# Graph network with three attention layers and one neighbour-aggregation layer

A Trainium2 kernel in Tile, and a series of changes to it. Each change is traced through the code, then its result is given.

The kernel runs attention layers `L0`, `L2` and `L3`, with `sage` between the first two, and normalizes rows after each. In `unit8`, one of eight `UNITS` walks over the NT source tiles: a step makes weights `t` and selectors `y`, multiplies values into `po`, and a delayed `den` multiplies the pieces in `sden` and `sm` into `pd`, from which the denominators come. `wide_rows` supplies a unit's row buffer from a rotating `ring`, unless `first_rows` already holds one, while background jobs and `aside` jobs run one per step. The tensor engine keeps program order; elsewhere data dependencies follow code order, and a new tile waits for the release of the older tile in its slot.

## The inputs

The reference program's inputs, by name, type and shape:

~~~text
x: float32 [3327, 512]
adj: int32 [3327, 3327]
L0_gnn_W: float32 [8, 512, 64]
L0_gnn_a: float32 [8, 128]
L1_gnn_W_nb: float32 [512, 512]
L1_gnn_b_nb: float32 [512]
L1_gnn_W_line: float32 [512, 512]
L1_gnn_b_line: float32 [512]
L2_gnn_W: float32 [512, 512]
L2_gnn_a: float32 [1, 8, 128]
L3_gnn_W: float32 [512, 512]
L3_gnn_a: float32 [256, 1]
~~~

## The kernel

This version passes the check below. Parts that the changes do not touch are left out, as marked.

~~~python
from contextlib import ExitStack
import concourse.bass as bass
import concourse.tile as tile
from concourse import mybir
from concourse._compat import with_exitstack
F32 = mybir.dt.float32
F32R = mybir.dt.float32r
BF = mybir.dt.bfloat16
F8 = mybir.dt.float8e4
I32 = mybir.dt.int32
AF = mybir.ActivationFunctionType
ALU = mybir.AluOpType
AX = mybir.AxisListType
PSUM = bass.MemoryType.PSUM
DRAM = bass.MemoryType.DRAM
P = 128
LN_EPS = 1e-5
ALPHA = 0.2
NEIGHBOURS = 64.0
RCLAMP = 82.0
STEP = float(2 ** 40)
def _row_pieces(n):
    return [(0, n)] if n % 16 == 0 else [(0, n // 16 * 16), (n // 16 * 16, n)]
# ... lines 24 to 34 left out
):
    nc = tc.nc
    N, F = x.shape
    NT = (N + P - 1) // P
    NP = NT * P
    LAST = N - (NT - 1) * P
    FC = F // P
    NS = F // P
    HALF = NT // 2
    FW = F // 2
    assert F == 512 and NT % 2 == 0 and N < NP and NT < 32
    IW = HALF * P
    NA = (HALF + 1) // 2
    WA, WB = NA * P, IW - NA * P
    CUTS = ((0, WA // 2), (WA // 2, WA), (WA, WA + WB // 2), (WA + WB // 2, IW))
    assert WA // 2 <= 512
    PIECES = (0, 48, 72, 32)
    QUADS = [(s, min(4, HALF - s)) for s in range(0, HALF, 4)]
    ctx.enter_context(tc.manual_schedule(engines={mybir.EngineType.PE}))
    const = ctx.enter_context(tc.tile_pool(name="const", bufs=1))
    dram = ctx.enter_context(tc.tile_pool(name="dram", bufs=1, space=DRAM))
    qp = ctx.enter_context(tc.tile_pool(name="q", bufs=2, space=PSUM))
    ident = const.tile([P, P], F32, name="ident")
# ... lines 58 to 60 left out
    upto = const.tile([P, P], BF, name="upto")
# ... lines 62 to 64 left out
    below = const.tile([P, P], BF, name="below")
# ... lines 66 to 70 left out
    onecol = const.tile([P, 63], BF, name="onecol")
    nc.gpsimd.memset(onecol, 0.0)
    nc.gpsimd.memset(onecol[:, 31:32], 1.0)
    below0 = const.tile([P, 1], F32, name="below0")
    nc.gpsimd.memset(below0, -200.0)
    eps = const.tile([P, 1], F32, name="eps")
    nc.gpsimd.memset(eps, LN_EPS)
    valid = const.tile([P, 1], F32, name="valid")
# ... lines 79 to 81 left out
    c1 = const.tile([P, 2, 16], F32, name="c1")
    c1w = const.tile([P, 2, 2, 4], F32, name="c1w")
# ... lines 84 to 91 left out
    wa = {li: const.tile([P, FC, 2 * H], F32, name=f"wa{li}") for li, H in ((2, 8), (3, 4))}
    xsum = const.tile([P, FC, NT], F32, name="xsum")
    rec = const.tile([P, NT, 8], F32, name="rec")
    ctd = dram.tile([NT + 1, NP], BF, name="ctd")
    hd = dram.tile([NP, F], F32, name="hd")
    xid = dram.tile([NP, F], F32, name="xid")
    x2 = dram.tile([NP, F], F32, name="x2")
    x3 = dram.tile([NP, F], F32, name="x3")
    md = dram.tile([NP, NP], F8, name="md")
    mask_at = []
    def load_tile(dst, src, t, eng):
        if src.shape[0] == N and t == NT - 1 and LAST < P:
            nc.gpsimd.memset(dst, 0.0)
            for a, z in _row_pieces(LAST):
                eng.dma_start(out=dst[a:z, :], in_=src[t * P + a:t * P + z, :])
        else:
            eng.dma_start(out=dst, in_=src[t * P:(t + 1) * P, :])
    def store_tile(dst, src, t, eng):
        if dst.shape[0] == N and t == NT - 1 and LAST < P:
            for a, z in _row_pieces(LAST):
# ... lines 112 to 114 left out
    def load_w(pool, src, name, eng=None):
        t = pool.tile([P, FC, src.shape[1]], F32, name=name)
        (eng or nc.scalar).dma_start(out=t, in_=src.rearrange("(c p) m -> p c m", p=P))
        return t
    def load_wide(t, src, eng):
        for e in range(2):
            eng.dma_start(out=t[:, :, e, :FW], in_=src[:, e * FW:(e + 1) * FW].rearrange("(c p) m -> p c m", p=P))
    def norm_rows(pool, ys, t0):
        n = len(ys)
        st = pool.tile([P, 4, 6], F32, name="st")
        mv = pool.tile([P, 4, 2], F32, name="mv")
        rs = pool.tile([P, 4, 2], F32, name="rs")
# ... lines 127 to 137 left out
    def finish_steps(pool, xin, layer, t0, n, hbufs=6, eng=nc.sync, xbufs=None, xpool=None, ebufs=None, pinned=False):
        H, D = layer.H, layer.D
        ys, xs, steps = [], [], []
        def load():
            for t in range(t0, t0 + n):
                xr = xpool.tile([P, F], F32, name="xr", tag="hb") if xpool else \
                    pool.tile([P, F], F32, name="xr", bufs=xbufs)
                h = pool.tile([P, F], F32, name="h", bufs=hbufs)
                load_tile(h, hd, t, eng)
                ys.append(h)
                load_tile(xr, xin, t, nc.gpsimd)
                xs.append(xr)
        def divide(s):
            h = ys[s]
            ins = nc.vector.tensor_tensor(h.rearrange("p (h d) -> p h d", h=H), h.rearrange("p (h d) -> p h d", h=H),
                                          rec[:, t0 + s, :H].rearrange("p (h e) -> p h e", e=1).to_broadcast([P, H, D]),
                                          op=ALU.mult)
            if pinned and t0 > 2:
                tc.keep_in_program_order(ins)
            if layer.elu:
                e = pool.tile([P, F], F32, name="e", bufs=ebufs)
                ins = nc.scalar.activation(e, h, AF.Exp)
                if pinned and layer.li == 2 and (t0, s) == (2, 0):
                    tc.keep_in_program_order(ins)
                xs.append(e)
        def add(s):
            h, xr = ys[s], xs[s]
            if layer.elu:
                nc.vector.scalar_tensor_tensor(xr, xs[n + s], 1.0, xr, op0=ALU.min, op1=ALU.add)
                nc.vector.scalar_tensor_tensor(h, h, 0.0, xr, op0=ALU.max, op1=ALU.add)
            else:
                nc.vector.tensor_tensor(h, h, xr, op=ALU.add)
        steps.append(load)
        if pinned:
            steps += [lambda s=s: divide(s) for s in range(n)] + [lambda s=s: add(s) for s in range(n)]
        else:
            for s in range(n):
                steps += [lambda s=s: divide(s), lambda s=s: add(s)]
        steps.append(lambda: norm_rows(pool, ys, t0))
        return ys, steps
    def finish(*a):
        ys, steps = finish_steps(*a)
        for f in steps:
            f()
        return ys
    class Layer:
        def __init__(self, li, H, elu):
# ... lines 185 to 187 left out
            self.vd = dram.tile([NP, F], F32, name=f"v{li}")
            self.rd = dram.tile([H, NP], F32, name=f"r{li}")
        def columns(self, pool):
            H, li = self.H, self.li
            self.dc = pool.tile([P, NT, H], F32, name=f"dc{li}")
        def more_columns(self, pool):
            H, li = self.H, self.li
            self.rc = pool.tile([P, NT, H], F32, name="rc")
            self.qc = pool.tile([P, NT, H], F32, name="qc")
            self.sc = pool.tile([P, NT, H], F32, name="sc")
            self.bi = pool.tile([P, NT, H], F32, name="bi")
        def piece_columns(self, pool):
            HS = self.HS
            self.sden = pool.tile([P, NT, 88 * HS], BF, name="sden")
            nc.gpsimd.memset(self.sden, 0.0)
            self.sm = pool.tile([P, NT, 32 * HS], BF, name="sm")
            nc.gpsimd.memset(self.sm, 0.0)
        def project1(self, pool, ps, xt, t, blocks=False):
            xT = pool.tile([P, FC, P], F32, name="xT")
            if blocks:
                tc.keep_in_program_order(nc.vector.transpose(xT, xt))
            else:
                pt = ps.tile([P, FC, P], F32, name="pt")
# ... lines 211 to 215 left out
        def project2(self, pool, bank, wsb, xT, t):
            H, D = self.H, self.D
# ... lines 218 to 222 left out
            vt = pool.tile([P, H, D], F32, name="vt")
# ... lines 224 to 233 left out
        def mean(self, pool, bank, wsb):
            xm = pool.tile([P, FC], F32, name="xm", bufs=1)
            nc.vector.tensor_reduce(xm, xsum, AX.X, ALU.add)
            ms = pool.tile([P, F], F32, name="ms", tag="vt")
# ... lines 238 to 244 left out
        def prepare(self, *args, **kwargs):
            for f in self.prepare_steps(*args, **kwargs):
                f()
        def prepare_steps(self, pool, half, tag="rr", bufs=2, pinned=False):
            H = self.H
# ... lines 250 to 256 left out
            def quad(s0, n):
                t0 = half * HALF + s0
                pr = qp.tile([P, 4 * P], F32, name="pr", tag="q")
                for s in range(n):
                    nc.tensor.transpose(pr[:H, s * P:(s + 1) * P], self.rc[:, t0 + s, :], ident)
                rr = pool.tile([H, 4 * P], F32, name="rr", tag=tag, bufs=bufs)
# ... lines 263 to 272 left out
        def cut(self, pool, half, tag="pc", bufs=1, pinned=False):
            H = self.H
            ts = slice(half * HALF, (half + 1) * HALF)
            qc, dc = self.qc[:, ts, :], self.dc[:, ts, :]
            pc = pool.tile([P, HALF, H, 8], BF, name="pc", tag=tag, bufs=bufs)
            nc.gpsimd.memset(pc, 0.0)
            rest = pool.tile([P, HALF, H], F32, name="rest", bufs=1)
            for c0 in (0, 3):
                if c0:
                    nc.vector.tensor_tensor(dc, dc, qc, op=ALU.mult)
                ins = nc.vector.tensor_copy(pc[:, :, :, c0], dc)
                if pinned:
                    tc.keep_in_program_order(ins)
                nc.vector.tensor_tensor(rest, dc, pc[:, :, :, c0], op=ALU.subtract)
                nc.vector.tensor_copy(pc[:, :, :, c0 + 1], rest)
                nc.vector.tensor_tensor(rest, rest, pc[:, :, :, c0 + 1], op=ALU.subtract)
                nc.vector.tensor_copy(pc[:, :, :, c0 + 2], rest)
            HS = self.HS
            sv = self.sden.rearrange("p t (k x) -> p t k x", k=HS)
            for s_ in range(NS):
                o = PIECES[s_]
                nc.vector.tensor_copy(sv[:, ts, :, o:o + 6], pc[:, :, s_ * HS:(s_ + 1) * HS, :6])
            for k in range(HS):
                m = self.sm[:, ts, 32 * k:32 * k + 32].rearrange("p t (s c) -> p t s c", c=8)
                for c0, f in ((0, -0.5), (3, -1.0)):
                    nc.vector.tensor_scalar(m[:, :, :, c0:c0 + 3], pc[:, :, k::HS, c0:c0 + 3], f, None,
                                            op0=ALU.mult)
        def rows(self, rp, half, s):
            r_ = rp[:, s % 2, :]
            nc.gpsimd.dma_start(out=r_, in_=self.rd[s:s + 1, half * IW:(half + 1) * IW].to_broadcast([P, IW]))
            return [r_]
        def wide_rows(self, ring, u):
            r_ = ring.pop(0)
            ring.append(r_)
            r_ = r_[0].tile([P, 2, IW], F32, name=r_[1])
# ... lines 308 to 314 left out
        def unit(self, pools, half, s, background, aside, final=None, ending=None):
            H, D, HS = self.H, self.D, self.HS
# ... lines 317 to 320 left out
            po = [po_p.tile([P, 512], F32, name=f"po{c}") for c in range(4)]
            if s == 0:
                self.pd = [po_p.tile([P, 512], F32, name=f"pd{c}") for c in range(2)]
                self.seen = set()
            pd, seen = self.pd, self.seen
            def den(j0, ys):
                def go(c, j, k, e, lhsT, rhs, w_, last):
                    kk = 2 * e + (k if HS == 2 else j % 2)
                    nc.tensor.matmul(pd[c][32 * kk:32 * kk + 32, :w_], lhsT, rhs,
                                     start=(kk, c) not in seen, skip_group_check=final is not None,
                                     stop=last and j >= NT - (1 if HS == 2 else 2))
                    seen.add((kk, c))
                def part(c, e):
                    return (c * (WA // 2), WA // 2) if e == 0 else (WA + c * (WB // 2), WB // 2)
                order = [(j, c, k, e) for j in (0, 1) for c in range(2) for k in range(2) for e in range(2)] \
                    if HS == 2 else [(j, c, 0, e) for c in range(2) for j in (0, 1) for e in range(2)]
                if s == (j0 // 2 % NS if HS == 2 else 0):
                    for j, c, k, e in order:
                        a_, w_ = part(c, e)
                        go(c, j0 + j, k, e, self.sm[:, j0 + j, 32 * k:32 * k + 32],
                           mask_at[0](j0 + j, i0 + a_, w_), w_, False)
                o = PIECES[s] - 8 * s
                for j, c, k, e in order:
                    a_, w_ = part(c, e)
                    go(c, j0 + j, k, e, self.sden[:, j0 + j, 88 * k + o:88 * k + o + 32],
                       ys[j][k][:, a_:a_ + w_], w_,
                       s == NS - 1 or final is not None and s > 0)
            def weights(j, k):
                h = heads[k]
                t = tp.tile([P, IW], F32, name="t")
                nc.vector.scalar_tensor_tensor(t, rb[k], self.qc[:, j, h:h + 1],
                                               mask_at[0](j, i0, IW), op0=ALU.max, op1=ALU.mult)
                y = yp.tile([P, IW], F8, name="y")
# ... lines 354 to 357 left out
            for j in range(NT):
                if j % 2 == 0:
                    vj = vp.tile([P, 2, P], F32, name="vj")
# ... lines 361 to 382 left out
            ob = sp.tile([P, IW], F32, name="ob", bufs=1)
# ... lines 384 to 392 left out
            def transposed(s0, n):
                pt = qp.tile([P, 4, P], F32, name="pt", tag="q")
# ... lines 395 to 398 left out
                if HS == 2 and half == 1 and s == NS - 1 and n < 4:
                    hb = vp.tile([P, n, P], F32, name="hb", tag="vj")
                elif HS == 2 and half == 1 and s == NS - 1 and s0 >= 8:
                    hb = sp.tile([P, 4, P], F32, name="hb", tag="db", bufs=1)
                else:
                    hb = sp.tile([P, 4, P], F32, name="hb")
# ... lines 405 to 414 left out
            else:
                for s0, n in QUADS:
                    jobs += [lambda s0=s0, n=n: transposed(s0, n), nothing]
            if s < NS - 1 and not (final and s > 0):
                return jobs
            ss = slice(0, NS) if not final else slice(0, 2) if s == 1 else slice(s, s + 1)
            hs = slice(ss.start * HS, ss.stop * HS)
            r_ = rec[:, t0:t0 + HALF, :H].rearrange("p t (s k) -> p t k s", k=HS)
            rc = self.rc[:, t0:t0 + HALF, :].rearrange("p t (s k) -> p t k s", k=HS)
            db = sp.tile([P, WA], F32, name="db", bufs=1)
            if WB < WA:
                nc.gpsimd.memset(db[64:, WB:], 0.0)
            by_pe = HS == 2 and half == 0 or final and s == NS - 1
            if not by_pe:
                end = half == 1 and s == NS - 1
                for c in range(2):
                    ins = nc.vector.transpose(db[:64, c * (WA // 2):(c + 1) * (WA // 2)], pd[c][:64, :WA // 2])
                    if end and c == 0:
                        tc.keep_in_program_order(ins)
                    nc.vector.transpose(db[64:, c * (WB // 2):(c + 1) * (WB // 2)], pd[c][64:, :WB // 2])
                red = sp.tile([P, WA // 32, 2, NS], F32, name="red", bufs=1)
                dv = db.rearrange("p (b s x) -> p b s x", s=NS, x=8)
                for o in range(2):
                    nc.vector.tensor_reduce(red[:, :, o, :], dv[:, :, :, 3 * o:3 * o + 3], AX.X, ALU.add)
                dd = dram.tile([P, WA // 32, 2 * NS], F32, name=f"dd{self.li}{half}{s}")
                nc.sync.dma_start(out=dd, in_=red.rearrange("p b o s -> p b (o s)"))
                held = []
                def place(pool=sp, tag="red", eng=nc.gpsimd):
                    pes = pool.tile([P, HALF, 2, 2, NS], F32, name="pes", tag=tag, bufs=1)
                    held.append(pes)
                    for kk in range(4):
                        q0, nq = (0, NA) if kk < 2 else (NA, HALF - NA)
                        src = dd[32 * kk:32 * kk + 32, :4 * nq].rearrange("i (q m) x -> m i q x", m=4)
                        for m in range(4):
                            ins = eng.dma_start(out=pes[32 * m:32 * m + 32, q0:q0 + nq, kk % 2]
                                                .rearrange("p q o s -> p q (o s)"), in_=src[m])
                            if end and kk + m == 0:
                                tc.keep_in_program_order(ins)
                nc.vector.tensor_copy(rec[:, t0:t0 + HALF, hs], self.rc[:, t0:t0 + HALF, hs])
                def finish_sums():
                    pes = held[0]
                    if HS == 1:
                        tc.keep_in_program_order(
                            nc.vector.tensor_tensor(pes[:, :, 0], pes[:, :, 0], pes[:, :, 1], op=ALU.add))
                    for k in range(HS):
                        ins = nc.vector.scalar_tensor_tensor(r_[:, :, k, ss], pes[:, :, k, 0, ss], 2.0, r_[:, :, k, ss],
                                                             op0=ALU.mult, op1=ALU.mult)
                        if HS > 1:
                            tc.keep_in_program_order(ins)
                        nc.vector.scalar_tensor_tensor(r_[:, :, k, ss], pes[:, :, k, 1, ss], -2.0, r_[:, :, k, ss],
                                                       op0=ALU.mult, op1=ALU.add)
                    nc.vector.reciprocal(rec[:, t0:t0 + HALF, hs], rec[:, t0:t0 + HALF, hs])
                if end:
                    self.late = [lambda pool: place(pool, "pes", nc.sync), lambda pool: finish_sums()]
                    return jobs
                if final and s > 1:
                    return [nothing, nothing, place, nothing, nothing, nothing, finish_sums] + jobs[2:]
                jobs += [nothing] * max(0, 7 - len(jobs))
                return jobs[:2] + [place] + jobs[2:7] + [finish_sums] + jobs[7:]
            for c in range(2):
                nc.scalar.copy(db[:64, c * (WA // 2):(c + 1) * (WA // 2)], pd[c][:64, :WA // 2])
                (nc.scalar.copy if HS == 2 else nc.vector.tensor_copy)(
                    db[64:, c * (WB // 2):(c + 1) * (WB // 2)], pd[c][64:, :WB // 2])
            held = []
            def sums():
                pe = po[0][:, :2 * HALF * H].rearrange("p (q o h) -> p q o h", q=HALF, o=2) if final else \
                    qp.tile([P, HALF, 2, H], F32, name="pe", tag="q")
                held.append(pe)
                for q in range(HALF):
                    e = int(q >= NA)
# ... lines 485 to 498 left out
            def step(k):
                if k < len(QUADS):
                    take.append(transposed(*QUADS[k]))
# ... lines 502 to 505 left out
        def attention(self, rp, extra=None, aside=(), later=None, final=None, ending=None):
            with tc.tile_pool(name="at_t", bufs=3 * self.HS, reuse_waits="tile") as tp, \
                    tc.tile_pool(name="at_y", bufs=4 * self.HS - (self.li == 0), reuse_waits="tile") as yp, \
                    tc.tile_pool(name="at_v", bufs=4, reuse_waits="tile") as vp, \
                    tc.tile_pool(name="at_s", bufs=2, reuse_waits="tile") as sp, \
                    tc.tile_pool(name="at_po", bufs=1, space=PSUM, reuse_waits="tile") as po_p:
# ... lines 512 to 533 left out
        def section(self, k):
            return self.parity if self.wide else k
        def base(self, k):
            return (k if self.wide else self.half) * IW
    UNITS = [Unit(0, 0, 1, half=0, head=0)] + \
        [Unit(1 + par, n, 3, head=2 * slot + par) for par in range(2) for n, slot in enumerate((1, 2, 3))] + \
        [Unit(3, 0, 1, half=1, head=0)]
    def part(c, e):
        return (c * (WA // 2), WA // 2) if e == 0 else (WA + c * (WB // 2), WB // 2)
    def unit8(self, pools, n, ring, background, aside, ending=None):
        tp, yp, vp, sp, po_p = pools
        u = UNITS[n]
        D = self.D
        rb, self.first_rows = self.first_rows or self.wide_rows(ring, u), None
        po = [po_p.tile([P, 512], F32, name=f"po{c}") for c in range(4)]
        if u.first:
            self.pd = [po_p.tile([P, 512], F32, name=f"pd{c}") for c in range(2)]
# ... lines 551 to 553 left out
        FV = D if u.wide else 2 * D
        def den(j, y):
            def go(c, k, e, lhsT, rhs, w_, last):
                kk = 2 * e + k
                nc.tensor.matmul(pd[c][32 * kk:32 * kk + 32, :w_], lhsT, rhs,
                                 start=(kk, c) not in seen, stop=last and j == NT - 1)
                seen.add((kk, c))
            order = [(c, k, e) for c in range(2) for k in range(2) for e in range(2)]
            if j % u.of == u.pos:
                for c, k, e in order:
                    a_, w_ = part(c, e)
                    x_ = 32 * u.section(k)
                    go(c, k, e, self.sm[:, j, x_:x_ + 32], mask_at[0](j, u.base(k) + a_, w_), w_, False)
            for c, k, e in order:
                a_, w_ = part(c, e)
                x_ = 88 * u.section(k) + PIECES[u.slot] - 8 * u.slot
                go(c, k, e, self.sden[:, j, x_:x_ + 32], y[:, k, a_:a_ + w_], w_, u.last)
# ... lines 571 to 580 left out
        for j in range(NT):
            if j % 2 == 0:
                vj = vp.tile([P, 2, FV], F32, name="vj")
                nc.sync.dma_start(out=vj, in_=self.vd[j * P:(j + 2) * P, f0:f0 + FV].rearrange("(t p) f -> p t f", p=P))
            if j not in made:
                js = (j, j + 1) if not u.wide and j in (0, NT - 2) else (j,)
                for j_ in js:
                    made[j_] = tp.tile([P, 2, IW], F32, name="t"), yp.tile([P, 2, IW], F8, name="y")
# ... lines 589 to 592 left out
            for c, (a_, z) in enumerate(CUTS):
                for k in range(2):
                    x_ = 0 if u.wide else k * D
                    nc.tensor.matmul(po[c][k * D:(k + 1) * D, :z - a_], vj[:, j % 2, x_:x_ + D],
                                     t[:, k, a_:z], start=j == 0, stop=j == NT - 1)
            late.append((j, y))
            while len(late) > 1 + (n == 0 and j < 2):
                den(*late.pop(0))
            if background:
                background.pop(0)()
            if aside:
                aside.pop(0)()
        if ending:
            ending(sp)
        den(*late.pop(0))
        ob = sp.tile([P, IW], F32, name="ob", bufs=1)
        for c, (a_, z) in enumerate(CUTS):
            nc.scalar.copy(ob[:, a_:z], po[c][:, :z - a_])
        end = n == len(UNITS) - 1
        def transposed(s0, n_):
            pt = qp.tile([P, 4, P], F32, name="pt", tag="q")
            for q in range(n_):
                nc.tensor.transpose(pt[:, q, :], ob[:, (s0 + q) * P:(s0 + q + 1) * P], ident)
            if end and n_ < 4:
                hb = vp.tile([P, n_, P], F32, name="hb", tag="vj")
            elif end and s0 >= 8:
                hb = sp.tile([P, 4, P], F32, name="hb", tag="db", bufs=1)
            else:
                hb = sp.tile([P, 4, P], F32, name="hb")
# ... lines 622 to 634 left out
        def by_head(a, k):
            t0 = u.base(k) // P
            return a[:, t0:t0 + HALF, :].rearrange("p t (s k) -> p t k s", k=2)[:, :, u.section(k), slots]
        db = sp.tile([P, WA], F32, name="db", bufs=1)
        if WB < WA:
            nc.gpsimd.memset(db[64:, WB:], 0.0)
        if not end:
# ... lines 642 to 645 left out
            def sums():
                pe = qp.tile([P, HALF, 2, 2 * NS], F32, name="pe", tag="q")
# ... lines 648 to 666 left out
        red = sp.tile([P, WA // 32, 2, NS], F32, name="red", bufs=1)
# ... lines 668 to 670 left out
        dd = dram.tile([P, WA // 32, 2 * NS], F32, name=f"dd{self.li}")
        nc.sync.dma_start(out=dd, in_=red.rearrange("p b o s -> p b (o s)"))
        held = []
        def place(pool):
            pes = pool.tile([P, HALF, 2, 2, NS], F32, name="pes", tag="pes", bufs=1)
            held.append(pes)
            for kk in range(4):
                q0, nq = (0, NA) if kk < 2 else (NA, HALF - NA)
                src = dd[32 * kk:32 * kk + 32, :4 * nq].rearrange("i (q m) x -> m i q x", m=4)
                for m in range(4):
                    ins = nc.sync.dma_start(out=pes[32 * m:32 * m + 32, q0:q0 + nq, kk % 2]
                                            .rearrange("p q o s -> p q (o s)"), in_=src[m])
                    if kk + m == 0:
                        tc.keep_in_program_order(ins)
        for k in range(2):
            nc.vector.tensor_copy(by_head(rec, k), by_head(self.rc, k))
        def finish_sums():
            pes = held[0]
            for k in range(2):
                r_ = by_head(rec, k)
                tc.keep_in_program_order(nc.vector.scalar_tensor_tensor(
                    r_, pes[:, :, k, 0, slots], 2.0, r_, op0=ALU.mult, op1=ALU.mult))
                nc.vector.scalar_tensor_tensor(r_, pes[:, :, k, 1, slots], -2.0, r_, op0=ALU.mult, op1=ALU.add)
                nc.vector.reciprocal(r_, r_)
        self.late = [place, lambda pool: finish_sums()]
        return jobs
    def attention8(self, ring, extra, aside, ending):
        with tc.tile_pool(name="at_t", bufs=3, reuse_waits="tile") as tp, \
                tc.tile_pool(name="at_y", bufs=3, reuse_waits="tile") as yp, \
                tc.tile_pool(name="at_v", bufs=3, reuse_waits="tile") as vp, \
                tc.tile_pool(name="at_s", bufs=2, reuse_waits="tile") as sp, \
                tc.tile_pool(name="at_po", bufs=1, space=PSUM, reuse_waits="tile") as po_p:
            jobs = []
            aside = list(aside)
            for n in range(len(UNITS)):
                jobs += extra(sp, n)
                jobs += unit8(self, (tp, yp, vp, sp, po_p), n, ring, jobs, aside,
                              ending if n == len(UNITS) - 1 else None)
            while jobs:
                jobs.pop(0)()
            for f in aside:
                f()
    def mask_load(pool, t, q, QW, eng):
# ... lines 714 to 716 left out
        raw = pool.tile([P, QW], I32, name="raw")
        for a, z in _row_pieces(n):
            eng.dma_start(out=raw[a:z, :w_], in_=adjT[t * P + a:t * P + z, i0:i0 + w_])
        return raw
    def mask_set(raw, t, q, QW, on_act=False):
        n = P if t < NT - 1 else LAST
        i0 = q * QW
# ... lines 724 to 727 left out
        return nc.vector.tensor_scalar(dst, raw[:n, :w_], 0.0, None, op0=ALU.is_gt, saturate=False)
    def mask_steps(pool, pieces, lag, on_act, pinned, ahead=0):
        held = []
        def step(k):
            if k < len(pieces):
                held.append(mask_load(pool, *pieces[k], nc.scalar if k < ahead else nc.sync))
            if k >= lag:
                ins = mask_set(held[k - lag], *pieces[k - lag], on_act=(k - lag) in on_act)
                if pinned:
                    tc.keep_in_program_order(ins)
                held[k - lag] = None
        return [lambda k=k: step(k) for k in range(len(pieces) + lag)]
    def count_jobs(pool, half):
        jobs = []
        for s0, n in QUADS:
            i0, w_ = (half * HALF + s0) * P, n * P
            held = {}
            def counts(lo, hi, i0=i0, w_=w_, held=held):
                if lo == 0:
                    held["p"] = qp.tile([P, 4 * P], F32, name="pct", tag="q")
# ... lines 748 to 751 left out
            def none(i0=i0, w_=w_, held=held):
                ct = pool.tile([P, 4 * P], BF, name="ct", tag="hb")
                nc.scalar.copy(ct[:, :w_], held["p"][:, :w_])
                pn = qp.tile([P, 4 * P], F32, name="pn", tag="q")
# ... lines 756 to 758 left out
                nb = pool.tile([P, 4 * P], F8, name="nb", tag="hb")
# ... lines 760 to 763 left out
    class MaskTiles:
        FIRST = 3
        def __init__(self):
            self.pools = ExitStack()
            self.tiles = {}
        def start(self):
            self.early = self.pools.enter_context(tc.tile_pool(name="mk_a", bufs=1, side="right", reuse_waits="tile"))
            self.tiles = {j: self.early.tile([P, NP], F8, name=f"mk{j}") for j in range(self.FIRST)}
        def rest(self):
            pool = self.pools.enter_context(tc.tile_pool(name="mk_b", bufs=1, reuse_waits="tile"))
            for j in range(self.FIRST, NT):
                self.tiles[j] = pool.tile([P, NP], F8, name=f"mk{j}")
        def load(self, j, half, eng=nc.sync):
            hs = slice(half * IW, (half + 1) * IW)
            ins = eng.dma_start(out=self.tiles[j][:, hs], in_=md[j * P:(j + 1) * P, hs])
            if eng is nc.sync:
                tc.keep_in_program_order(ins)
        def at(self, j, i, w_):
            return self.tiles[j][:, i:i + w_]
    mask_tiles = MaskTiles()
    def sage(first, first_pool, xin, prev, nxt, wsrc, dst, ring):
        G = 2
        GW = G * P
        blocks = [(b * G, b * GW) for b in range(NT // G)]
        order = [(b, t) for b in range(len(blocks)) for t in range(0, NT, 2)]
        RING, AHEAD, FIRST = 16, 8, 8
        with tc.tile_pool(name="sg_z", bufs=1, reuse_waits="tile") as zp, \
                tc.tile_pool(name="sg_k", bufs=1, reuse_waits="tile") as kpa, \
                tc.tile_pool(name="sg_m", bufs=2, reuse_waits="tile") as mbp, \
                tc.tile_pool(name="sg_c", bufs=3, reuse_waits="tile") as cyp:
            groups = [(b, t) for b in range(NT // G) for t in range(0, NT, 4)]
            carry = {}
            def load_carry():
                b, t = groups.pop(0)
                n = min(4, NT - t)
                cy = cyp.tile([P, 4, GW], BF, name="cy")
# ... lines 800 to 804 left out
            zs_ = [zp.tile([P, HALF, 2, F], F32R, name=f"zs{i}") for i in range(2)]
            def zs(t, c):
                return zs_[t // HALF][:, t % HALF, c, :]
            mbs, pks, pools_k = {}, [], [kpa]
            kts = {}
            def load_block(b, t):
                if t == 0:
                    mbs[b] = mbp.tile([P, NT, GW], F8, name="mb")
                nc.sync.dma_start(out=mbs[b][:, t:t + 2, :], in_=md[t * P:(t + 2) * P, b * GW:(b + 1) * GW]
                                  .rearrange("(t p) i -> p t i", p=P))
            def seed(pool, tag):
                pks[:] = [pool.tile([P, 2, GW], F32, name=f"pk{i}", tag=tag or f"pk{i}") for i in range(2)]
                for pk in pks:
                    nc.tensor.matmul(pk, upto, mbs[0][:, 0:2, :], start=True, stop=True)
# ... lines 819 to 824 left out
            def kept():
# ... lines 826 to 835 left out
                kt = pools_k[r >= FIRST].tile([P, 2, GW], F32R, name=f"kt{r}")
# ... lines 837 to 841 left out
            with tc.tile_pool(name="sa_w", bufs=1, reuse_waits="tile") as wp, \
                    tc.tile_pool(name="sa", bufs=2, reuse_waits="tile") as fp, \
                    tc.tile_pool(name="sa_t", bufs=2, reuse_waits="tile") as sp, \
                    tc.tile_pool(name="sa_ps", bufs=2, space=PSUM, reuse_waits="tile") as ps:
                wn = load_w(wp, wnT, "wn", nc.gpsimd)
                wl = load_w(wp, wlT, "wl", nc.gpsimd)
                blb = wp.tile([P, F], F32, name="blb")
                nc.gpsimd.dma_start(out=blb, in_=bl.to_broadcast([P, F]))
                def step1(xt):
                    pt = ps.tile([P, FC, P], F32, name="pt")
                    for c in range(FC):
                        nc.tensor.transpose(pt[:, c, :], xt[:, c * P:(c + 1) * P], ident)
                    xT = sp.tile([P, FC, P], F32, name="xT")
                    nc.scalar.copy(xT, pt)
                    return xT
                def step2(xt, xT, t):
                    pz = ps.tile([P, F], F32, name="pz")
                    for c in range(FC):
                        nc.tensor.matmul(pz, xT[:, c, :], wn[:, c, :], start=c == 0, stop=c == FC - 1)
                    pi = ps.tile([P, F], F32, name="pi")
# ... lines 862 to 865 left out
                    xi = sp.tile([P, F], F32, name="xi")
# ... lines 867 to 870 left out
                cr = fp.tile([NT, P], BF, name="cr", bufs=1)
                nc.sync.dma_start(out=cr, in_=ctd[NT:NT + 1, :].rearrange("o (t p) -> (o t) p", p=P))
                cnt = zp.tile([P, 3, NT], F32, name="cnt")
                pend = None
                ahead = first
                for t0 in range(0, NT, 2):
# ... lines 877 to 879 left out
                    if t0 == 8:
                        cf = fp.tile([NT, P], F32, name="cf", bufs=1)
                        nc.scalar.copy(cf, cr)
                        pt = ps.tile([P, FC, P], F32, name="pt")
# ... lines 884 to 912 left out
            with tc.tile_pool(name="sb_w", bufs=1, reuse_waits="tile") as wp, \
                    tc.tile_pool(name="sb_k", bufs=1, reuse_waits="tile") as kpb, \
                    tc.tile_pool(name="sb", bufs=1, reuse_waits="tile") as sp, \
                    tc.tile_pool(name="sb_ps", bufs=1, space=PSUM, reuse_waits="tile") as ps, \
                    tc.tile_pool(name="sb_pk", bufs=1, space=PSUM, reuse_waits="tile") as pkp:
                pools_k.append(kpb)
                wsb = wp.tile([P, FC, 2, FW + nxt.H], F32, name="wsb")
                load_wide(wsb, wsrc, nc.sync)
                def bank(e):
                    return qp.tile([P, 512], F32, name="pw1", tag="q") if e else \
                        ps.tile([P, 512], F32, name="pw0")
                bnb = wp.tile([P, F], F32, name="bnb")
# ... lines 925 to 928 left out
                def output(acc, t):
                    xi = sp.tile([P, F], F32, name="xi")
                    nc.gpsimd.dma_start(out=xi, in_=xid[t * P:(t + 1) * P, :])
                    y = sp.tile([P, F], F32, name="y", bufs=2)
# ... lines 933 to 939 left out
                    yx = sp.tile([P, FC, P], F32, name="yx")
# ... lines 941 to 945 left out
                for b in range(len(blocks)):
                    t0, i0 = blocks[b]
                    for s in range(G):
                        acc = ps.tile([P, F], F32, name="acc", bufs=2)
# ... lines 950 to 965 left out
                        def job1(y=y, t=t0 + s, held=held):
                            held["xT"] = nxt.project1(sp, ps, y, t, t < NT - 1)
# ... lines 968 to 979 left out
    def third(first):
        with tc.tile_pool(name="col3", bufs=1) as cp:
            rp = mask_tiles.early.tile([P, 2, IW], F32, name="rba")
# ... lines 983 to 985 left out
            with tc.tile_pool(name="p_w", bufs=1, reuse_waits="tile") as wp, \
                    tc.tile_pool(name="p", bufs=3, reuse_waits="tile") as pp, \
                    tc.tile_pool(name="p_f", bufs=2, reuse_waits="tile") as fp, \
                    tc.tile_pool(name="p_ps", bufs=2, space=PSUM, reuse_waits="tile") as ps:
                wsb = wp.tile([P, FC, 2, FW + L3.H], F32, name="wsb")
                def bank(e):
                    return ps.tile([P, 512], F32, name=f"pw{e}")
# ... lines 993 to 1029 left out
            with tc.tile_pool(name="f3", bufs=2) as fp, tc.tile_pool(name="f4", bufs=1) as gp:
                g = gp.tile([P, HALF, F], F32, name="g")
                st = gp.tile([P, HALF, 2, 6], F32, name="st4")
                mv = gp.tile([P, HALF, 2], F32, name="mv4")
                rs = gp.tile([P, HALF, 2], F32, name="rs4")
                FB = F - P
                none = lambda: None
                def store(y, t, k):
                    store_tile(out, y, t, (nc.sync, nc.gpsimd)[k % 2])
# ... lines 1039 to 1044 left out
                            def stores(ys=ys, t0=t0):
                                for q, y in enumerate(ys):
                                    store_tile(out, y, t0 + q, nc.sync)
# ... lines 1048 to 1060 left out
                def first_slots(q0, n):
                    y = g[:, q0:q0 + n, :2 * P]
                    xe = []
                    def divide():
                        xr = fp.tile([P, 2, 2 * P], F32, name="xr")
                        nc.gpsimd.dma_start(out=xr[:, :n], in_=x3[(HALF + q0) * P:(HALF + q0 + n) * P, :2 * P]
                                            .rearrange("(q p) f -> p q f", p=P))
                        for q in range(q0, q0 + n):
                            yq = g[:, q, :2 * P].rearrange("p (h d) -> p h d", d=P)
                            nc.vector.tensor_tensor(yq, yq, rec[:, HALF + q, :2].rearrange("p (h e) -> p h e", e=1)
                                                    .to_broadcast([P, 2, P]), op=ALU.mult)
                        e = fp.tile([P, 2, 2 * P], F32, name="e")
                        nc.scalar.activation(e[:, :n], y, AF.Exp)
                        xe.extend((xr, e))
                    def add():
                        xr, e = xe
                        nc.vector.scalar_tensor_tensor(xr[:, :n], e[:, :n], 1.0, xr[:, :n], op0=ALU.min, op1=ALU.add)
                        nc.vector.scalar_tensor_tensor(y, y, 0.0, xr[:, :n], op0=ALU.max, op1=ALU.add)
                    return [divide, add]
                def final(s, q0, n, pt):
# ... lines 1081 to 1086 left out
                    def divide():
                        held["h"] = fp.tile([P, 4, P], F32, name="h", bufs=2) if q0 < 8 or s < NS - 1 else \
                            fp.tile([P, n, P], F32, name=f"h{q0}", bufs=1)
                        return nc.vector.tensor_tensor(held["h"][:, :n], pt[:, :n], rec[:, HALF + q0:HALF + q0 + n, s:s + 1]
                                                       .to_broadcast([P, n, P]), op=ALU.mult)
                    def exp():
                        held["e"] = fp.tile([P, 4, P], F32, name="e") if q0 < 8 or s < NS - 1 else \
                            fp.tile([P, n, P], F32, name=f"e{q0}", bufs=1)
                        return nc.scalar.activation(held["e"][:, :n], held["h"][:, :n], AF.Exp)
                    def add1():
                        return nc.vector.scalar_tensor_tensor(y, held["e"][:, :n], 1.0, y, op0=ALU.min, op1=ALU.add)
                    def add2():
                        return nc.vector.scalar_tensor_tensor(y, held["h"][:, :n], 0.0, y, op0=ALU.max, op1=ALU.add)
# ... lines 1100 to 1136 left out
    f0 = fin0.enter_context(tc.tile_pool(name="fin0", bufs=1, side="right"))
    with tc.tile_pool(name="mask0", bufs=1, reuse_waits="tile") as mp0, \
            tc.tile_pool(name="col0", bufs=1) as cp, \
            tc.tile_pool(name="at_r0", bufs=1, reuse_waits="tile") as rp:
        ring = [(rp, "rba")]
        mask0 = mp0.tile([P, NT, NP], F8, name="mask")
# ... lines 1143 to 1146 left out
        with tc.tile_pool(name="p_w", bufs=1, reuse_waits="tile") as wp, \
                tc.tile_pool(name="p", bufs=3, reuse_waits="tile") as pp, \
                tc.tile_pool(name="p_r", bufs=8, reuse_waits="tile") as rw0, \
                tc.tile_pool(name="p_ps", bufs=2, space=PSUM, reuse_waits="tile") as ps:
# ... lines 1151 to 1155 left out
            def load(t):
                xt = pp.tile([P, F], F32, name="xt", bufs=5)
                load_tile(xt, x, t, nc.sync if t < 3 else nc.gpsimd)
                return xt
            def attend(pool, tag, dst, wT, a, k, held):
                H = a.shape[1] // 2
                wt = pool.tile([P, F], F32, name="wt", tag=tag, bufs=FC if tag == "wt" else 2)
                nc.scalar.dma_start(out=wt, in_=wT[k * P:(k + 1) * P, :])
                if k == 0:
                    held["a"] = pool.tile([P, FC, 2 * H], F32, name=f"asb{H}", bufs=1)
                    nc.scalar.dma_start(out=held["a"], in_=a.rearrange("(c p) m -> p c m", p=P))
                    held["p"] = qp.tile([P, FC, 2 * H], F32, name="pa", tag="q")
# ... lines 1168 to 1174 left out
            def bank(e):
                return ps.tile([P, 512], F32, name=f"pw{e}")
            xT = L0.project1(pp, ps, load(0), 0)
            held = {}
            wsb = wp.tile([P, FC, 2, FW + L0.H], F32, name="wsb")
# ... lines 1180 to 1199 left out
        def first_jobs(pool, n):
# ... lines 1201 to 1205 left out
            if n == 2:
                jobs = []
                for li, wT, a in ((2, w2T, a2), (3, w3T, a3)):
                    held = {}
                    jobs += [lambda k=k, li=li, wT=wT, a=a, held=held:
                             attend(f0, "h", wa[li], wT, a, k, held) for k in range(FC)]
                return jobs
            if n == 3:
                return [lambda t=t: tc.keep_in_program_order(
                    nc.sync.dma_start(out=md[t * P:(t + 1) * P, :], in_=mask0[:, t, :])) for t in range(NT)]
            return []
        pieces = [(t, q, IW // 4) for t in range(NT) for q in range(4, 8)]
        rest = ExitStack()
        rawp = rest.enter_context(tc.tile_pool(name="raw", bufs=3))
        ring.insert(0, (rest.enter_context(tc.tile_pool(name="at_s0", bufs=1, reuse_waits="tile")), "rbb"))
        msteps = mask_steps(rawp, pieces, 2, [k for k in range(len(pieces)) if k % 9 in (1, 3, 5, 7)], True)
        def some(n):
            for f in msteps[n:n + 3]:
                f()
        ends = []
        attention8(L0, ring, first_jobs, [lambda n=n: some(n) for n in range(0, len(msteps), 3)],
                     ending=lambda sp: ends.extend(finish(f0, x, L0, 0, 2, 2, nc.sync, None, sp)))
        rest.close()
    with tc.tile_pool(name="col2", bufs=1) as cp:
        L2.columns(cp)
        L2.more_columns(cp)
        ring = []
        sage(ends, fin0, x, L0, L2, w2, x2, ring)
        with tc.tile_pool(name="fin2", bufs=1, side="right") as f2:
            ends = []
            mask_at[0] = mask_tiles.at
            mask_tiles.rest()
            with tc.tile_pool(name="at_r2", bufs=1, reuse_waits="tile") as rp, \
                    tc.tile_pool(name="more2", bufs=1, reuse_waits="tile") as mp:
                ring.insert(0, (rp, "rbb"))
                L2.piece_columns(mp)
                def second_jobs(pool, n):
                    if n == 0:
                        return [lambda: L2.cut(mp, 0, "pc", 1, True)] + [lambda: None] * 2 + \
                            [lambda: L2.prepare(mp, 1, "rr", 1, True), lambda: L2.cut(mp, 1, "pc", 1, True)]
                    return []
                def reload(j):
                    if j + mask_tiles.FIRST < NT:
                        mask_tiles.load(j + mask_tiles.FIRST, 0)
                    mask_tiles.load(j, 1)
                attention8(L2, ring, second_jobs, [lambda j=j: reload(j) for j in range(NT)],
                           ending=lambda sp: ends.extend(finish(f2, x2, L2, 0, 2, 2, nc.sync, None, sp, 1)))
            third(ends)
        mask_tiles.pools.close()
def _layout(inputs):
    import numpy as np
    def flat(v):
        return np.ascontiguousarray(v)
# ... lines 1259 to 1276 left out
def kernel(**inputs):
# ... lines 1278 to 1281 left out
    for name, a in _layout(inputs).items():
        arrays[f"in_{name}_dram"] = a
        args.append(nc.dram_tensor(f"in_{name}_dram", a.shape, mybir.dt.from_np(a.dtype),
                                   kind="ExternalInput").ap())
    n, f = arrays["in_x_dram"].shape
    args.append(nc.dram_tensor("out_0_dram", (n, f), F32, kind="ExternalOutput").ap())
# ... lines 1288 to 1292 left out
~~~

## The check

Each version is built for the chip and then run in the instruction-level simulator with its race detector on. The run must end, and the outputs must be finite and agree with the reference within bounds. A version can fail by a data race (a PSUM bank conflict among them), a semaphore race, a deadlock, NaN or inf, wrong values, a read of memory that it has not written, or a refusal by the build. The simulator fills memory that was never written with NaN and refuses most reads of bytes that still belong to an earlier tile. Tile gives a tile its slot at its first write; tiles of one tag take their slots in the order in which the code first writes them, while other ready work may be reordered; a deadlock over slots is found when the kernel is built.

## Change 1, to the kernel above

~~~diff
--- before.py
+++ after.py
@@ -596,7 +596,7 @@
                     nc.tensor.matmul(po[c][k * D:(k + 1) * D, :z - a_], vj[:, j % 2, x_:x_ + D],
                                      t[:, k, a_:z], start=j == 0, stop=j == NT - 1)
             late.append((j, y))
-            while len(late) > 1 + (n == 0 and j < 2):
+            if j:
                 den(*late.pop(0))
             if background:
                 background.pop(0)()
@@ -1217,7 +1217,7 @@
         pieces = [(t, q, IW // 4) for t in range(NT) for q in range(4, 8)]
         rest = ExitStack()
         rawp = rest.enter_context(tc.tile_pool(name="raw", bufs=3))
-        ring.insert(0, (rest.enter_context(tc.tile_pool(name="at_s0", bufs=1, reuse_waits="tile")), "rbb"))
+        ring.append((rest.enter_context(tc.tile_pool(name="at_s0", bufs=1, reuse_waits="tile")), "rbb"))
         msteps = mask_steps(rawp, pieces, 2, [k for k in range(len(pieces)) if k % 9 in (1, 3, 5, 7)], True)
         def some(n):
             for f in msteps[n:n + 3]:
@@ -1241,7 +1241,7 @@
                 L2.piece_columns(mp)
                 def second_jobs(pool, n):
                     if n == 0:
-                        return [lambda: L2.cut(mp, 0, "pc", 1, True)] + [lambda: None] * 2 + \
+                        return [lambda: None, lambda: L2.cut(mp, 0, "pc", 1, True)] + [lambda: None] * 2 + \
                             [lambda: L2.prepare(mp, 1, "rr", 1, True), lambda: L2.cut(mp, 1, "pc", 1, True)]
                     return []
                 def reload(j):
~~~

The change has `unit8` issue `den` one step behind in every unit, puts "rbb" after "rba" in the first layer's `ring`, and starts layer 2's `cut` one background job later. Two things are to be checked: whether `cut` writes `sden` and `sm` before the first `den` that reads them, and whether `wide_rows` refills "rba" only after its earlier readers.

In layer 2, `piece_columns` zeroes `self.sden` and `self.sm`; `cut` for half 0 then writes their source tiles 0 to `HALF - 1`. `second_jobs` now starts with an empty job and `unit8` pops one job per step, so `cut` is popped at j=1. There `if j:` stands above `background.pop(0)()`: `den` for j=0 is issued first. Dependencies take code order, so its matmuls read zeros and `cut` waits behind them. Source rows 0 to 127 are missing from unit 0's `pd`.

Pools `at_r0` and `at_s0` have `bufs=1`, so a new "rba" tile gets its slot only when all accessors of the older one have finished. That place holds.

The numerators in `po` still contain tile 0. A target row that takes nearly all of its weight from that tile is left with a sum that is far too small, or 0, and its reciprocal enters `rec`. `divide` multiplies `h` by it, and `nc.scalar.activation(e, h, AF.Exp)` meets values whose exponential overflows, or infinities; the Trainium skill's page "ScalarE: Activation LUTs" gives +Inf for exp of +Inf.

Verdict: it produces NaN or inf.

Result: the version produced NaN or inf.

~~~text
NonfiniteError: dt.float32@h_18117_set:[[512, 128], [1, 512]]_acted has 637 nonfinite elements, 0.97198486328125%
~~~

## Change 2, to the kernel above

~~~diff
--- before.py
+++ after.py
@@ -1217,7 +1217,7 @@
         pieces = [(t, q, IW // 4) for t in range(NT) for q in range(4, 8)]
         rest = ExitStack()
         rawp = rest.enter_context(tc.tile_pool(name="raw", bufs=3))
-        ring.insert(0, (rest.enter_context(tc.tile_pool(name="at_s0", bufs=1, reuse_waits="tile")), "rbb"))
+        ring.append((rest.enter_context(tc.tile_pool(name="at_s0", bufs=1, reuse_waits="tile")), "rbb"))
         msteps = mask_steps(rawp, pieces, 2, [k for k in range(len(pieces)) if k % 9 in (1, 3, 5, 7)], True)
         def some(n):
             for f in msteps[n:n + 3]:
~~~

The change appends the "rbb" entry to the first layer's `ring` instead of inserting it at the front, so the rotation of row buffers starts at the other entry. Two things are to be checked: whether each `wide_rows` load into "rba" waits for the previous unit's last read of it, and whether that wait can always be met by work not queued behind it.

Up to the changed line the printed code puts only `(rp, "rba")` in `ring`, so a `first_rows` tile made from it is an "rba" tile. Afterwards the order is "rba", "rbb". `wide_rows` pops the head, appends it again and makes a `[P, 2, IW]` tile, so the next call takes "rba" once more and later calls alternate. Pools `at_r0` and `at_s0` have `bufs=1`: one slot per name. A tile's release depends on all its accessors, so the first write of a new "rba" tile waits for the older tile's last read, even when neighbouring units share the slot.

The call stands at the top of `unit8`, before the loop over `range(NT)`. `rb` is local to one call, and the preceding unit's loop, which makes its `t` and `y` tiles, is written before that call returns. The `t` and `y` slots it needs are freed by `po` and `den` matmuls that are also earlier in program order. Every wait therefore points backward in the code, and no circle closes. `rest.close()` comes after `attention8` has returned, when the last "rbb" reader is already written.

Verdict: it passes the check.

Result: the version passed the check.

## Change 3, on top of change 2

~~~diff
--- before.py
+++ after.py
@@ -1237,11 +1237,11 @@
             mask_tiles.rest()
             with tc.tile_pool(name="at_r2", bufs=1, reuse_waits="tile") as rp, \
                     tc.tile_pool(name="more2", bufs=1, reuse_waits="tile") as mp:
-                ring.insert(0, (rp, "rbb"))
+                ring.append((rp, "rbb"))
                 L2.piece_columns(mp)
                 def second_jobs(pool, n):
                     if n == 0:
-                        return [lambda: L2.cut(mp, 0, "pc", 1, True)] + [lambda: None] * 2 + \
+                        return [lambda: None, lambda: L2.cut(mp, 0, "pc", 1, True)] + [lambda: None] * 2 + \
                             [lambda: L2.prepare(mp, 1, "rr", 1, True), lambda: L2.cut(mp, 1, "pc", 1, True)]
                     return []
                 def reload(j):
~~~

The change appends layer 2's "rbb" entry to `ring` instead of inserting it first, and puts an empty job ahead of layer 2's background jobs. Two things are to be checked: whether `cut` for the first half fills `sden` and `sm` before the first `den` reads them, and whether "rba" is rewritten, by `wide_rows` and later in `third`, only after its readers finish.

`unit8` pops one background job per step, below the `while` that issues `den`. With the new list the empty job runs at j=0 and `cut` for half 0 at j=1. For n=0 the bound `1 + (n == 0 and j < 2)` is 2 in those steps, and `late` holds 1 and then 2 entries, so no `den` is issued. At j=2 there are 3 entries against a bound of 1, and `den` runs for tiles 0 and 1. `cut` is earlier in the code, so those matmuls depend on its writes to `sden` and `sm` for `ts`, which covers tiles 0 to `HALF - 1`.

The append makes "rbb" the last entry of `ring`, so an "rba" entry ahead of it is popped first, and neighbouring units may both take it. Each new tile in its slot waits for all accessors of the older one. `wide_rows` is called after the preceding unit's loop is written, and `third(ends)` after `attention8` returns; its "rba" tile comes from `mask_tiles.early`, with `bufs=1`. These waits all point to earlier code, so they are met.

Verdict: it passes the check.

Result: the version passed the check.
